# A change to a kernel

A Trainium2 kernel in Tile. Each change is traced through the code before it is run; then its result is given, and at the end why.

## The inputs

The reference program's inputs, by name, type and shape:

~~~text
x: float32 [2, 256, 64, 64]
L0_conv_gn_gamma: float32 [256]
L0_conv_gn_beta: float32 [256]
L0_conv_w_qkv: float32 [768, 256]
L0_conv_w_proj: float32 [256, 256]
L0_conv_b_proj: float32 [256]
L1_conv_W: float32 [256, 4]
L1_conv_b: float32 [256]
L2_conv_w1: float32 [64, 256]
L2_conv_bn1_g: float32 [64]
L2_conv_bn1_b: float32 [64]
L2_conv_bn1_m: float32 [64]
L2_conv_bn1_v: float32 [64]
L2_conv_woff: float32 [27, 64, 3, 3]
L2_conv_boff: float32 [27]
L2_conv_w2: float32 [64, 64, 3, 3]
L2_conv_dcn_b: float32 [64]
L2_conv_bn2_g: float32 [64]
L2_conv_bn2_b: float32 [64]
L2_conv_bn2_m: float32 [64]
L2_conv_bn2_v: float32 [64]
L2_conv_w3: float32 [256, 64]
L2_conv_bn3_g: float32 [256]
L2_conv_bn3_b: float32 [256]
L2_conv_bn3_m: float32 [256]
L2_conv_bn3_v: float32 [256]
L3_conv_gn1_g: float32 [256]
L3_conv_gn1_b: float32 [256]
L3_conv_dw1: float32 [256, 1, 7, 7]
L3_conv_pw1: float32 [18, 256, 1, 1]
L3_conv_pwb1: float32 [18]
L3_conv_w1: float32 [256, 256, 3, 3]
L3_conv_b1: float32 [256]
L3_conv_gn2_g: float32 [256]
L3_conv_gn2_b: float32 [256]
L3_conv_dw2: float32 [256, 1, 7, 7]
L3_conv_pw2: float32 [18, 256, 1, 1]
L3_conv_pwb2: float32 [18]
L3_conv_w2: float32 [256, 256, 3, 3]
L3_conv_b2: float32 [256]
~~~

## The kernel

This version passes the check below. Parts that the changes do not touch are left out, as marked.

~~~python
import heapq
import itertools
from collections import deque
from contextlib import ExitStack
import concourse.bass as bass
import concourse.tile as tile
from concourse import mybir
from concourse.bass_utils import run_bass_kernel_spmd
from concourse.masks import make_identity
F32 = mybir.dt.float32
BF16 = mybir.dt.bfloat16
I32 = mybir.dt.int32
# ... lines 13 to 15 left out
PSUM = bass.MemoryType.PSUM
DRAM = bass.MemoryType.DRAM
P = 128
B, C, H, W = 2, 256, 64, 64
HW = H * W
NB = HW // 512
CM = 64
K2 = 9
EPS = 1e-5
DWK = 7
EARLY = 2
GH, GW = H + 1, W + 2
# ... lines 28 to 30 left out
V_GN_G, V_GN_B, V_CB = (26, 32), (28, 34), (30, 36)
V_COLS = 38
class Bank:
# ... lines 34 to 38 left out
    def later(self, f):
        if self.put_off:
            self.late.append(f)
        else:
            f()
# ... lines 44 to 46 left out
class Net:
    def __init__(self, ctx, tc, a, out):
        self.tc, self.nc, self.a, self.out = tc, tc.nc, a, out
        nc = self.nc
        const = ctx.enter_context(tc.tile_pool(name="const", bufs=1))
        self.small = ctx.enter_context(tc.tile_pool(name="small", bufs=2))
        dram = ctx.enter_context(tc.tile_pool(name="dram", bufs=1, space=DRAM))
# ... lines 54 to 57 left out
        self.sel = const.tile([P, 32], F32, name="sel")
        self.shift = const.tile([P, DWK, 32], F32, name="shift")
        self.later = [(self.sel, a["sel"]), (self.shift, a["shift"])]
        self.img2, self.img3, self.x2d = [], [], []
        self.xn_d, self.xa_d = [], []
        for b in range(B):
            self.img2.append(dram.tile([GH * GW, 2 * CM], F32, name=f"img2_{b}"))
            self.img3.append(dram.tile([GH * GW, 2 * C], F32, name=f"img3_{b}"))
            self.x2d.append(dram.tile([C, HW], F32, name=f"x2d_{b}"))
            self.xn_d.append(dram.tile([C, HW], F32, name=f"xn_{b}"))
            self.xa_d.append(dram.tile([C, HW], F32, name=f"xa_{b}"))
# ... lines 69 to 142 left out
    def attention(self, bott):
        tc, nc, a = self.tc, self.nc, self.a
        with ExitStack() as ctx:
            wp = ctx.enter_context(tc.tile_pool(name="att_w", bufs=1))
            xp = ctx.enter_context(tc.tile_pool(name="att_x", bufs=4))
            qp = ctx.enter_context(tc.tile_pool(name="att_q", bufs=2))
            kp = ctx.enter_context(tc.tile_pool(name="att_k", bufs=5))
            vp = ctx.enter_context(tc.tile_pool(name="att_v", bufs=6))
            ep = ctx.enter_context(tc.tile_pool(name="att_e", bufs=4))
            etp = ctx.enter_context(tc.tile_pool(name="att_et", bufs=2))
            work = ctx.enter_context(tc.tile_pool(name="att_work", bufs=2))
            one = ctx.enter_context(tc.tile_pool(name="att_one", bufs=1))
            bt = bott.pools(ctx)
            psc = ctx.enter_context(tc.tile_pool(name="att_sc", bufs=2, space=PSUM))
# ... lines 157 to 160 left out
            def rows(t):
# ... lines 162 to 214 left out
            def make_q(u, i, x, dst):
# ... lines 216 to 225 left out
                def copy():
                    nc.scalar.mul(t, dst, 64**-0.5)
                    for j in range(2):
                        nc.sync.dma_start(s[halves[j], :], t[halves[1 - j], :])
# ... lines 230 to 256 left out
            def position_term(i):
                pt = psc.tile([P, 2, 512], F32, name="sc")
# ... lines 259 to 271 left out
            def begin():
# ... lines 273 to 279 left out
                xs = {}
# ... lines 281 to 283 left out
                for c in range(4):
# ... lines 285 to 289 left out
                    k[0].append(kp.tile([P, 2, 512], F32, name="k"))
# ... lines 291 to 295 left out
                    v[0].append(vp.tile([P, 8, P], F32, name="v"))
# ... lines 297 to 316 left out
            last = len(units) * per_unit
# ... lines 318 to 357 left out
            class Block:
# ... lines 359 to 400 left out
                def spread(self):
                    pt = ps([P, 512])[:64, :P]
# ... lines 403 to 408 left out
                    for h in range(2):
                        src = d[8 * h : 8 * h + 8].rearrange("(c t) q -> c (t q)", t=2)
# ... lines 411 to 426 left out
                def fetch(self):
# ... lines 428 to 430 left out
                    if hp == 0:
                        src = rows(Block.pos_d)[:, :, 512 * i : 512 * i + 512]
                        self.pos = one.tile([P, 2, 512], F32, name="pos")
                        nc.sync.dma_start(self.pos, src)
                def project(self, ob):
# ... lines 436 to 452 left out
                    if ob == 1:
                        nc.sync.dma_start(
                            rows(self.xa_d[b])[:, :, 512 * i : 512 * i + 512], self.res
                        )
                def second_layer(self):
                    bott.first(units[self.u][0], self.i // 2, self.res, bt, ps)
# ... lines 459 to 484 left out
            def exponentials(n, s):
# ... lines 486 to 488 left out
                nc.scalar.activation(
                    e.rearrange("p j n -> p (j n)"), s, AF.Exp,
                    bias=blk.low[:, g, c : c + 1], accum_out=blk.sum[:, g, c : c + 1],
                )
                return e
            def turn(e):
                out = [ptp.tile([P, 8, 64], F32, name="tt") for _ in range(2)]
                for m in range(8):
                    for half, pt in zip(halves, out):
                        nc.tensor.transpose(
                            pt[:, m, :],
# ... lines 500 to 503 left out
            def keep(n, pts, engine):
# ... lines 505 to 507 left out
                for j, pt in enumerate(pts):
                    at = P * t + 64 * j
                    dst = ets[n // 4][:, :, h, at : at + 64]
                    if j and (u < 2 or h == 0 or t):
                        if engine == "DVE":
                            nc.vector.tensor_copy(dst, pt)
                    elif engine == "ACT":
                        nc.scalar.copy(dst, pt)
            def attend(n):
                j, part = divmod(n, 4)
                u, i, c, _, _ = parts(4 * j)
                if part == 0:
                    now["av"] = pav.tile([P, 256], F32, name="av")
                for m in (2 * part, 2 * part + 1):
                    for h in range(2):
                        nc.tensor.matmul(
                            now["av"][halves[h], :],
                            lhsT=v[u][c][:, m, halves[h]],
                            rhs=ets[j][:, m, h, :],
                            start=(m == 0),
                            stop=(m == 7),
                        )
                if part == 3:
# ... lines 531 to 536 stand in the diff
            nc.gpsimd.memset(share, 0.0)
            ets, now = {}, {}
            back = []
            def background(count):
                for g in list(back):
                    while count:
                        r = next(g, None)
                        if r is None:
                            back.remove(g)
                            break
                        if not r:
                            break
# ... lines 549 to 553 left out
            while n < last + 4 or back or more or any(own.values()):
                u, d = divmod(n, per_unit)
                if d == 0 and u < len(units):
                    plan_unit(u)
                    if u == 0:
                        back.append(prepare(1))
                    if u == 1:
                        back.append(bott.before(0, bt, ps))
                    if u == 2:
                        back.append(first_batch())
                    if u == 3:
                        back.insert(0, bott.before(1, bt, ps))
                        back.append(self.early_samples(bott, bt, held, xp, vp, kp, ps))
                def small(at):
                    steps = own.pop(at, ())
# ... lines 569 to 572 left out
                if n - 1 in pts:
                    p = pts.pop(n - 1)
# ... lines 575 to 577 left out
                sc = [scores(m) for m in (n + 2, n + 3) if m < last]
                for m in range(len(sc)):
                    lowest(n + 2 + m, sc[m])
                if n < last:
                    p = turn(e.pop(n))
                    keep(n, p, "DVE")
                if sc:
                    e[n + 2] = exponentials(n + 2, sc[0])
                if n < last:
                    keep(n, p, "ACT")
                small(n)
                if 4 <= n < last + 4:
                    attend(n - 4)
                    attend(n - 3)
                small(n + 1)
                if n < last:
                    pts[n + 1] = turn(e.pop(n + 1))
                if sc:
# ... lines 596 to 602 stand in the diff
        nc = self.nc
        p = pool.tile([P, 4, K2, 2], F32, name="pos")
        off = pt[:, :, 0 : 2 * K2].rearrange("p j (k t) -> p j k t", t=2)
        nc.vector.tensor_tensor(p, off, base[:, 4 * i : 4 * i + 4], ALU.add)
        if mask:
            mk = pool.tile([P, 4, K2], F32, name="mask")
            nc.vector.tensor_scalar_max(mk, pt[:, :, 2 * K2 : 3 * K2], -87.0)
        yield False
        if mask:
            nc.scalar.activation(mk, mk, AF.Exp, scale=-1.0)
        nc.vector.tensor_scalar(p, p, float(H), -1.0, ALU.min, ALU.max)
        whole = pool.tile([P, 4, K2, 2], I32, name="whole")
        nc.vector.tensor_copy(whole, p)
        yield True
        f = pool.tile([P, 4, K2, 2], F32, name="floor")
        nc.vector.tensor_copy(f, whole)
        g = pool.tile([P, 4, K2, 2], F32, name="above")
        nc.vector.tensor_tensor(g, f, p, ALU.is_gt)
        yield False
        nc.vector.tensor_tensor(f, f, g, ALU.subtract)
        nc.vector.tensor_scalar_min(f, f, float(H - 1))
        w = pool.tile([P, 2, 4, K2, 2], F32, name="wt")
        nc.vector.tensor_tensor(w[:, 1], p, f, ALU.subtract)
        yield False
        nc.vector.tensor_scalar(w[:, 0], w[:, 1], -1.0, 1.0, ALU.mult, ALU.add)
        at = pool.tile([P, 4, K2], F32, name="at")
        nc.vector.scalar_tensor_tensor(
            at, f[:, :, :, 0], float(GW), f[:, :, :, 1], ALU.mult, ALU.add
        )
        nc.vector.tensor_scalar_add(idx, at, float(GW + 1))
        yield True
        if mask:
            nc.vector.tensor_scalar_add(mk, mk, 1.0)
            nc.vector.reciprocal(mk, mk)
            yield False
            for s in range(2):
                nc.vector.tensor_mul(w[:, s, :, :, 1], w[:, s, :, :, 1], mk)
            yield False
        for s in range(4):
            nc.vector.tensor_mul(w4[:, :, :, s], w[:, s % 2, :, :, 0], w[:, s // 2, :, :, 1])
        yield True
    def filters(self, wf, cb, dw, pw):
        T = DWK * DWK
        self.nc.vector.tensor_tensor(
            wf,
            dw[:, cb].unsqueeze(2).to_broadcast([P, T, 2 * K2]),
            pw[:, cb].unsqueeze(1).to_broadcast([P, T, 2 * K2]),
            ALU.mult,
        )
    def offsets(self, i, srcs, wt, bias, base, idx, w4, pool, wide, ps, odp=None, y0=0, later=lambda f: f()):
        nc, half, size = self.nc, DWK // 2, DWK
        m = size * 2 * K2
        pd = ps([P, 512])
        order = [half] + [t for t in range(size) if t != half]
        n = 0
        for s, src in enumerate(srcs):
            for t in order:
                y = 8 * i + t - half
                r0, r1 = max(0, -y), min(8, H - y)
                nc.tensor.matmul(
                    pd[:m, r0 * W : r1 * W],
                    lhsT=wt(s, t),
                    rhs=src[:, (y + r0 - y0) * W : (y + r1 - y0) * W],
# ... lines 666 to 670 left out
        later(
            lambda: nc.scalar.copy(
                wide[:m, :, half : half + W], pd[:m].rearrange("p (r w) -> p r w", w=W)
# ... lines 674 to 677 left out
        sums = pz.rearrange("p (r w) -> p r w", w=W)
        for t in range(size):
            g = t % 4
            nc.tensor.matmul(
                sums[32 * g : 32 * g + 32],
                lhsT=self.shift[:m, t, :],
                rhs=wide[:m, :, t : t + W],
# ... lines 685 to 688 left out
        od = odp() if odp else pool.tile([P, 512], F32, name="od")
        later(lambda: nc.scalar.activation(od, pz, AF.Identity, bias=bias))
        yield
        pt = ps([P, 4, 32])
        for j in range(4):
            nc.tensor.matmul(
                pt[:, j, :], lhsT=od[:, j * P : (j + 1) * P], rhs=self.sel, start=True, stop=True
            )
        yield "bank"
        for _ in self.corners(i, pt, False, base, idx, w4, pool):
            yield
    def gather(self, dst, img, idx):
        self.nc.gpsimd.indirect_dma_start(
            out=dst,
            out_offset=None,
            in_=img,
            in_offset=bass.IndirectOffsetOnAxis(ap=idx, axis=0),
        )
    class Bottleneck:
        GROUPS = [(0, 1), (2, 3), (4, 5), (6, 7), (8,)]
        CORNERS = NB + EARLY + 1
        def __init__(self, ctx, net):
            self.net = net
            nc, a, tc = net.nc, net.a, net.tc
# ... lines 713 to 718 stand in the diff
            self.woff = wp.tile([CM, K2, 32], F32, name="woff")
            self.w2 = wp.tile([P, 5, CM], F32, name="w2")
            self.w3 = wp.tile([CM, C], F32, name="w3")
            self.gmask = wp.tile([P, P], F32, name="gmask3")
            self.base = wp.tile([P, HW // P, K2, 2], F32, name="base")
            net.later += [
                (self.w1, a["bw1"]),
                (self.woff, a["woff"]),
                (self.w2[:, 0:4, :], a["bw2"][0:512].rearrange("(c p) o -> p c o", p=P)),
                (self.w2[0:64, 4, :], a["bw2"][512:576]),
                (self.w3, a["bw3"]),
                (self.gmask, a["gmask"][:, 1, :]),
                (self.base, a["base"]),
            ]
            self.stats = {}
            self.boff = wp.tile([P, 1], F32, name="boff")
            nc.vector.memset(self.boff, 0.0)
            nc.vector.tensor_copy(self.boff[32:64], net.vec[0:32, V_BOFF : V_BOFF + 1])
            self.od = wp.tile([P, 512], F32, name="bod")
            nc.gpsimd.memset(self.od, 0.0)
# ... lines 739 to 747 stand in the diff
            self.net.nc.sync.dma_start(
                t, src.rearrange("(cb p) n -> p cb n", p=P)[:, :, 512 * i : 512 * i + 512]
            )
            return t
        def first(self, b, i, x, pools, ps):
            net, nc, h = self.net, self.net.nc, self.h
            s, t = net.bn_s, net.bn_t
            def rows(i):
                if (b, i) not in h:
                    h[b, i] = pools["h"].tile([CM, 10 * W], F32, name="h")
                return h[b, i]
# ... lines 759 to 768 left out
            where = [(rows(i), 1, 0, 4), (rows(i), 5, 4, 4)]
            if i > 0:
                where.append((rows(i - 1), 9, 0, 1))
            if i < NB - 1:
                where.append((rows(i + 1), 0, 7, 1))
            def copy():
                for dst, r, r0, n in where:
                    p = slice(0, CM) if r0 < 4 else slice(CM, P)
                    r0 %= 4
                    nc.scalar.activation(
                        dst[:, r * W : (r + n) * W], pc[p, r0 * W : (r0 + n) * W], AF.Relu,
                        scale=s[p, 0:1], bias=t[p, 0:1],
                    )
            ps.later(copy)
            self.blocks[b] = i + 1
        def before(self, b, pools, ps):
            net, nc = self.net, self.net.nc
            work, h = pools["work"], self.h
            img = net.img2[b].rearrange("(y x) (s c) -> y x s c", x=GW, c=CM)
            def image(i):
                pt = ps([P, 4, CM])
                for j in range(4):
                    nc.tensor.transpose(
                        pt[:, j, :], h[b, i][:, W + j * P : W + j * P + P], net.ident[:CM, :CM]
                    )
                t = work.tile([P, 4, CM], F32, name="imgt")
                nc.vector.tensor_copy(t, pt)
                for r in range(2):
                    for s in range(2):
                        y0 = 8 * i + r + 1 - s
# ... lines 799 to 857 stand in the diff
            steps = []
            for i in range(NB):
                for g in range(5):
                    for j in range(4) if g < 4 else (0, 2):
                        steps.append((i, g, (j,) if g < 4 else (j, j + 1)))
            fours = {}
            def gather(n):
                if n < len(steps):
                    i, g, js = steps[n]
                    fours[n] = pools["g"].tile([P, 2, 4, CM], F32, name="bfour")
                    for m, (j, k) in enumerate((j, k) for j in js for k in self.GROUPS[g]):
                        net.gather(fours[n][:, m].rearrange("p s c -> p (s c)"), net.img2[b], self.idx[b, i][:, j, k : k + 1])
            def weigh(n):
                i, g, js = steps[n]
                four, ks = fours.pop(n), self.GROUPS[g]
                w = self.w4[b, i]
                w = w[:, js[0], ks[0] : ks[0] + 2, :] if g < 4 else w[:, js[0] : js[0] + 2, ks[0], :]
                nc.vector.tensor_tensor(
                    four, four, w.unsqueeze(3).to_broadcast([P, 2, 4, CM]), ALU.mult
                )
                return four
            def add(n, four, sampled):
                i, g, js = steps[n]
                engine = (nc.gpsimd, nc.vector)[b]
                sm = pools["s"].tile([P, 2, CM], F32, name="bsmp")
                engine.tensor_add(four[:, :, 0:2, :], four[:, :, 0:2, :], four[:, :, 2:4, :])
                engine.tensor_add(sm, four[:, :, 0, :], four[:, :, 1, :])
                if g < 4:
                    sampled.append(sm.rearrange("p n f -> p (n f)"))
                else:
                    sampled.extend(sm[:, m, :] for m in range(2))
            def transpose(g, sampled):
                n = CM * len(self.GROUPS[g])
                pt = ps([P, 512])
                for j, sm in enumerate(sampled):
                    nc.tensor.transpose(pt[:n, j * P : (j + 1) * P], sm[:, :n], net.ident)
                st = pools["t"].tile([P, 512], F32, name="bst")
                ps.later(lambda: nc.scalar.copy(st[:n], pt[:n]))
                return st
            def second(sts):
                out = ps([P, 256])
                for g, st in enumerate(sts):
# ... lines 900 to 908 left out
                h2 = pools["t"].tile([P, 512], F32, name="bst")[:CM]
                def copy():
                    for j in range(2):
                        p = slice(CM * j, CM * j + CM)
                        nc.scalar.activation(
                            h2[:, 256 * j : 256 * j + 256], out[p], AF.Relu,
                            scale=s[p, 1:2], bias=t[p, 1:2],
                        )
                ps.later(copy)
# ... lines 918 to 926 left out
            def fourth(i, ob, x):
                xs = x[:, ob, :]
                nc.vector.tensor_scalar(xs, xs, t[:, 2 + ob : 3 + ob], 0.0, ALU.add, ALU.max)
                nc.vector.bn_stats(self.stats[b][:, ob, i, :], xs)
            while b not in self.done:
                yield False
            self.stats[b] = net.norm_stats()
            ahead = self.ahead
            for n in range(ahead):
                gather(n)
                yield "a"
            sampled, todo, order = [], [], itertools.count()
            def later(n, f):
                heapq.heappush(todo, (n, next(order), f))
            for n, (i, g, js) in enumerate(steps):
# ... lines 942 to 945 left out
                four = weigh(n)
                yield "b"
                add(n, four, sampled)
# ... lines 949 to 953 left out
                later(n + 2, lambda g=g, sm=sampled, sts=sts: sts.append(transpose(g, sm)))
                sampled = []
                if g == 4:
                    del self.idx[b, i]
                    later(n + 3, lambda sts=sts, h2=h2: h2.append(second(sts)))
                    for ob in range(2):
                        def out(i=i, ob=ob, x=x):
                            fourth(i, ob, x)
                            if ob == 1:
                                dst = net.x2d[b].rearrange("(cb p) n -> p cb n", p=P)
                                nc.sync.dma_start(dst[:, :, 512 * i : 512 * i + 512], x)
                        later(
                            n + 5 + 2 * ob, lambda i=i, ob=ob, x=x, h2=h2: third(i, ob, h2[0], x)
                        )
                        later(n + 6 + 2 * ob, out)
            while todo:
                heapq.heappop(todo)[2]()
                yield "any"
    def early_image(self, bott, pools, ps):
        nc, x2d = self.nc, self.x2d[0]
        sc, sh = self.norm_scale(bott.stats[0], bott.gmask, V_GN_G[0], V_GN_B[0], ps)
        yield True
        v = self.img3[0].rearrange("(y x) (s c) -> y x s c", x=GW, c=C)
        ahead = bott.block(pools["x"], x2d, 0)
        for i in range(NB):
            x = ahead
            if i < NB - 1:
                ahead = bott.block(pools["x"], x2d, i + 1)
            for cb in range(2):
                nc.scalar.activation(
                    x[:, cb, :], x[:, cb, :], AF.Relu,
                    scale=sc[:, cb : cb + 1], bias=sh[:, cb : cb + 1],
                )
            dst = self.xn_d[0].rearrange("(cb p) n -> p cb n", p=P)
            nc.sync.dma_start(dst[:, :, 512 * i : 512 * i + 512], x)
            yield True
            for g in range(2):
                pt = ps([P, 2, C])
                for j in range(2):
                    px = (2 * g + j) * P
                    for cb in range(2):
                        nc.tensor.transpose(
                            pt[:, j, cb * P : cb * P + P], x[:, cb, px : px + P], self.ident
                        )
                t = pools["g"].tile([P, 2, 4, CM], F32, name="bfour")
                t = t.rearrange("p j s c -> p j (s c)")
                nc.vector.tensor_copy(t, pt)
                for r in range(2):
                    for s in range(2):
                        y0 = 8 * i + 4 * g + r + 1 - s
                        dst = v[y0 : y0 + 3 : 2, 1 : W + 1, s, :].rearrange("j x c -> x j c")
                        nc.sync.dma_start(dst, t[64 * r : 64 * r + 64])
                yield True
    def early_samples(self, bott, pools, held, xp, vp, kp, ps):
        nc, a = self.nc, self.a
        T, half = DWK * DWK, DWK // 2
        xs = [vp.tile([P, 8, P], F32, name="v").rearrange("p m c -> p (m c)") for _ in range(2)]
        src = self.xn_d[0].rearrange("(cb p) n -> p cb n", p=P)
        def rows(i):
            return max(0, 8 * i - half), min(H, 8 * i + 8 + half)
        def load(i):
            y0, y1 = rows(i)
            for cb in range(2):
                nc.sync.dma_start(xs[cb][:, : (y1 - y0) * W], src[:, cb, y0 * W : y1 * W])
        xbs = [xp.tile([P, 2, 512], F32, name="xb") for _ in range(4)]
        held.append(xbs.pop())
        t = pools["t"].tile([P, 512], F32, name="bst")
        dw = t[:, : 2 * T].rearrange("p (c t) -> p c t", c=2)
        pw = t[:, 2 * T : 2 * T + 4 * K2].rearrange("p (c o) -> p c o", c=2)
# ... lines 1023 to 1048 stand in the diff
            idx = bott.corner.tile([P, 4, K2], I32, name="bidx")
            w4 = self.early[i] = bott.corner.tile([P, 4, K2, 4], F32, name="bw4")
            steps = self.offsets(
                i, xs,
                lambda s, row: wf[s][:, DWK * row : DWK * row + DWK, :].rearrange(
                    "p t o -> p (t o)"
                ),
                self.vec[:, V_PWB : V_PWB + 1],
                bott.base, idx, w4, pools["work"], wide, ps,
                odp=lambda: pools["t"].tile([P, 512], F32, name="bst"), y0=rows(i)[0],
                later=ps.later,
            )
            mine = False
            for done in steps:
                if done == "bank":
                    continue
                while bott.lock and not mine:
                    yield False
                bott.lock = mine = True
                yield True
# ... lines 1069 to 1074 stand in the diff
    def deform(self, bott):
        tc, nc, a = self.tc, self.nc, self.a
        with ExitStack() as ctx:
            gp = ctx.enter_context(tc.tile_pool(name="df_g", bufs=10))
# ... lines 1079 to 1085 stand in the diff
            ptp = ctx.enter_context(tc.tile_pool(name="df_pt", bufs=2, space=PSUM))
            pop = ctx.enter_context(tc.tile_pool(name="df_po", bufs=1, space=PSUM))
            T = DWK * DWK
            ps = Bank(pmisc)
            def pd(shape):
                return pdw.tile(shape, F32, name="pd")
            x, stats = {}, dict(bott.stats)
            def load(b, src, pool):
                x[b] = pool.tile([P, 2, HW], F32, name=f"x{b}")
                src = src.rearrange("(cb p) n -> p cb n", p=P)
                for i in range(4):
                    cols = slice(1024 * i, 1024 * i + 1024)
                    queue = (nc.gpsimd, nc.sync)[b]
                    queue.dma_start(x[b][:, :, cols], src[:, :, cols])
            base = bott.base
            def offset_weights(l):
# ... lines 1102 to 1104 left out
                pw = wp.tile([P, 2, 2 * K2], F32, name="pw")
# ... lines 1106 to 1108 left out
                self.wf = wp.tile([P, 2, T, 2 * K2], F32, name="wf")
                for cb in range(2):
                    self.filters(self.wf[:, cb], cb, dw, pw)
                    yield
            wc = {}
            def conv_weight(l, k):
                src = a["dcw"][l].rearrange("(c p) o -> p c o", p=P)
                wc[k] = wp.tile([P, 2, C], F32, name=f"wc{k}")
                queue = (nc.gpsimd, nc.sync)[l]
                queue.dma_start(wc[k], src[:, 2 * k : 2 * k + 2, :])
            def image(b, l):
                if l == 0:
                    load(b, self.x2d[b], ctx.enter_context(tc.tile_pool(name="df_x1", bufs=1)))
                sc, sh = yield from self.norm_steps(
                    stats[b], bott.gmask, V_GN_G[l], V_GN_B[l], ps
                )
                yield
                v = self.img3[b].rearrange("(y x) (s c) -> y x s c", x=GW, c=C)
                for i in range(NB):
                    for cb in range(2):
                        xs = x[b][:, cb, 512 * i : 512 * i + 512]
                        nc.scalar.activation(
                            xs, xs, AF.Relu, scale=sc[:, cb : cb + 1], bias=sh[:, cb : cb + 1]
                        )
                        yield
                    t = work.tile([P, 4, C], F32, name="imgt")
                    for g in range(2):
                        pt = ps([P, 2, C])
                        for j in range(2):
                            px = (4 * i + g * 2 + j) * P
                            for cb in range(2):
                                nc.tensor.transpose(
                                    pt[:, j, cb * P : cb * P + P],
# ... lines 1142 to 1145 left out
                        nc.vector.tensor_copy(t[:, g * 2 : g * 2 + 2, :], pt)
                        if g == 1:
                            for r in range(2):
                                for s in range(2):
                                    y0 = 8 * i + r + 1 - s
                                    dst = v[y0 : y0 + 7 : 2, 1 : W + 1, s, :]
                                    nc.sync.dma_start(
                                        dst.rearrange("j x c -> x j c"),
# ... lines 1154 to 1156 left out
            IMAGE = 4 + 6 * NB + 1
            corners = {(0, 0, i): (None, w4) for i, w4 in self.early.items()}
            def offsets(b, l):
                if b == 0:
                    yield from offset_weights(l)
                wf = self.wf
                for i in range(EARLY if (b, l) == (0, 0) else 0, NB):
                    idx = cp.tile([P, 4, K2], I32, name="didx")
                    w4 = cp.tile([P, 4, K2, 4], F32, name="dw4")
                    corners[b, l, i] = idx, w4
                    yield from self.offsets(
                        i,
                        [x[b][:, cb, :] for cb in range(2)],
                        lambda s, row: wf[:, s, DWK * row : DWK * row + DWK, :].rearrange(
                            "p t o -> p (t o)"
                        ),
                        self.vec[:, V_PWB + l : V_PWB + l + 1],
                        base, idx, w4, work, ods[i % 2], pd,
                    )
# ... lines 1176 to 1183 left out
            fours, smps, pts, sts, outs, ress = {}, {}, {}, {}, {}, {}
# ... lines 1185 to 1188 left out
            def gather(s):
                if s < ALL:
                    n, i, k, j = parts(s)
                    b, l = layers[n]
                    fours[s] = gp.tile([P, 4, C], F32, name="four")
                    four = fours[s].rearrange("p s c -> p (s c)")
                    if n == 0 and i < EARLY:
                        queue = nc.gpsimd if s < AHEAD else nc.sync
                        m = 4 * k + j
                        queue.dma_start(four, self.samp_d[i][m * P : m * P + P, :])
                        return
                    idx = corners[b, l, i][0]
                    self.gather(four, self.img3[b], idx[:, j, k : k + 1])
            def weight(s, c):
                n, i, k, j = parts(s)
                w4 = corners[(*layers[n], i)][1]
                return w4[:, j, k, c : c + 1]
            def first(s):
                if s < ALL:
                    smps[s] = sp.tile([P, C], F32, name="smp")
                    nc.scalar.mul(smps[s], fours[s][:, 0], weight(s, 0))
            def others(s):
                if s < ALL:
                    four = fours.pop(s)
                    for c in range(1, 4):
                        nc.vector.scalar_tensor_tensor(
                            smps[s], four[:, c], weight(s, c), smps[s], ALU.mult, ALU.add
                        )
            def turn(s):
                if 0 <= s < ALL:
                    u, j = divmod(s, 4)
                    if j == 0:
                        pts[u] = ptp.tile([P, 2, 512], F32, name="pt")
                    smp = smps.pop(s)
# ... lines 1223 to 1228 left out
            def evacuate(u):
                if 0 <= 4 * u < ALL:
                    sts[u] = tp.tile([P, 2, 512], F32, name="st")
                    nc.scalar.copy(sts[u], pts.pop(u))
            def product(u, q, s):
                if not 0 <= 4 * u < ALL:
                    return
                n, i, k, _ = parts(4 * u)
                ob, c = divmod(q, 2)
                if k == 0 and c == 0:
                    outs[ob] = pop.tile([P, 512], F32, name=f"out{ob}")
                nc.tensor.matmul(
# ... lines 1241 to 1244 left out
                    stop=(k == K2 - 1 and c == 1),
                )
                if q == 3:
                    del sts[u]
                    if n == 1 and i == NB - 1:
                        conv_weight(1, k)
                if k == K2 - 1 and c == 1:
                    finish(n, i, ob, s)
            def finish(n, i, ob, s):
                b, l = layers[n]
                out = outs[ob]
                cols = slice(512 * i, 512 * i + 512)
                rows = slice(ob * P, ob * P + P)
                bias = self.vec[:, V_CB[l] + ob : V_CB[l] + ob + 1]
                if l == 0:
                    xs = x[b][:, ob, cols]
                    def first_layer():
                        nc.scalar.activation(xs, out, AF.Identity, bias=bias)
                    due.setdefault(s + 1, []).append(first_layer)
                    due.setdefault(s + 3, []).append(
                        lambda: nc.vector.bn_stats(stats[b][:, ob, i, :], xs)
                    )
                else:
                    res = work.tile([P, 512], F32, name="res")
                    nc.sync.dma_start(res, self.x2d[b][rows, cols])
                    def second_layer():
                        nc.vector.scalar_tensor_tensor(res, out, bias, res, ALU.add, ALU.add)
                        nc.sync.dma_start(self.out[b, rows, cols], res)
                    due.setdefault(s + 2, []).append(second_layer)
            class Side:
                def __init__(self, start, rate, steps, more=lambda s: 0):
                    self.start, self.rate, self.steps, self.count = start, rate, steps, 0
                    self.more = more
                def follow(self, s):
                    while self.steps and self.count < self.rate * (s - self.start) + self.more(s):
                        self.count += 1
                        try:
                            next(self.steps)
                        except StopIteration:
# ... lines 1284 to 1290 stand in the diff
            conv_weight(0, AHEAD)
            begun = offsets(0, 0)
            next(begun)
# ... lines 1294 to 1299 stand in the diff
            for s in range(ALL + 12):
                n = s // LAYER
                if s == LAYER:
                    stats[1] = self.norm_stats()
                gather(s + AHEAD)
                first(s + 1)
                others(s)
                if (s - 6) % 4 == 0:
                    evacuate((s - 6) // 4)
                product(*divmod(s - 7, 4), s)
# ... lines 1310 to 1315 stand in the diff
                        seconds = None
                        stats[1] = bott.stats[1]
                        inner.close()
                        images.append(Side(s, 0.9, image(*layers[1])))
                if s % LAYER == LAYER // 2 and 1 <= n < len(layers) - 1:
                    images.append(
                        Side(s, IMAGE / (LAYER // 2 - LEAD - 12), image(*layers[n + 1]))
                    )
                if s % LAYER == LAYER - LEAD - 8 and n + 1 < len(layers):
                    for o in images + offs:
                        for _ in o.steps or ():
                            pass
                    images, offs = [], []
                    offs.append(Side(s, OFFS / BLOCK, offsets(*layers[n + 1])))
                for o in images + offs:
                    o.follow(s)
    def run(self):
        with ExitStack() as ctx:
            bott = self.Bottleneck(ctx, self)
            engines = mybir.EngineType
            ctx.enter_context(
# ... lines 1337 to 1340 left out
            self.attention(bott)
            self.deform(bott)
def _layout(i):
# ... lines 1344 to 1351 left out
    for s in ("v", "g", "m", "b"):
        vec += [f"L2_conv_bn{n}_{s}" for n in (1, 2, 3)]
# ... lines 1354 to 1364 left out
    arrays = {
# ... lines 1366 to 1371 left out
        "woff": padded(i["L2_conv_woff"].reshape(27, CM, K2).transpose(1, 2, 0)),
# ... lines 1373 to 1375 left out
        "pw": np.stack(
            [blocks(i[f"L3_conv_pw{n}"].reshape(2 * K2, C).T) for n in (1, 2)]
# ... lines 1378 to 1384 left out
    row = one[:, None, None] - 2 * K2 * np.arange(DWK)[None, :, None]
    arrays["shift"] = ((row == np.arange(32)) & (row < 2 * K2)).astype(np.float32)
    arrays["sel"] = (one[:, None] % 32 == np.arange(32)[None, :]).astype(np.float32)
    tap = np.arange(K2)
    pixel = np.arange(HW // P)[None, :] * P + one[:, None]
    arrays["base"] = np.stack(
        [
            (pixel // W)[:, :, None] + tap // 3 - 1,
            (pixel % W)[:, :, None] + tap % 3 - 1,
# ... lines 1394 to 1416 left out
~~~

## The check

Each version is built for the chip and then run in the instruction-level simulator with its race detector on. The run must end, and the outputs must be finite and agree with the reference within bounds. A version can fail by a data race, a semaphore race, a deadlock, NaN or inf, wrong values, a read of memory that it has not written, or a refusal by the build. The simulator fills memory that was never written with NaN and refuses most reads of bytes that still belong to an earlier tile. Tile gives a tile its slot at its first write; tiles of one tag take their slots in the order in which the code first writes them, while other ready work may be reordered; a deadlock over slots is found when the kernel is built.

## Change 1, to the kernel above

~~~diff
--- before.py
+++ after.py
@@ -531,6 +531,7 @@
                     blocks[j // 4].product(c, now["av"])
                     del ets[j]
             def first_batch():
+                yield from bott.last(0, bt, ps)
                 yield from bott.conv(0, bt, ps)
                 yield from self.early_image(bott, bt, ps)
             share = one.tile([P, 64], F32, name="share")
@@ -596,7 +597,7 @@
                     e[n + 3] = exponentials(n + 3, sc[1])
                 if u or n % 8 == 0:
                     background(1)
-                for _ in range(1 + (n % 16 in (10, 14))):
+                for _ in range(1 + (n % 16 in (10, 12, 14))):
                     more = self.sample()
                 n += 2
     def corners(self, i, pt, mask, base, idx, w4, pool):
@@ -713,6 +714,10 @@
             wp = ctx.enter_context(tc.tile_pool(name="bt_w", bufs=1))
             self.corner = ctx.enter_context(tc.tile_pool(name="bt_c", bufs=self.CORNERS))
             self.idx, self.w4 = {}, {}
+            self.kept = {
+                n: ctx.enter_context(tc.tile_pool(name=f"bt_{n}", bufs=bufs))
+                for n, bufs in (("h", 3), ("work", 1))
+            }
             self.lock = False
             self.h, self.blocks, self.done = {}, [0] * B, set()
             self.w1 = wp.tile([P, 2, CM], F32, name="w1")
@@ -739,9 +744,9 @@
         def pools(self, ctx, gathers=5):
             self.ahead = gathers - 1
             tc = self.net.tc
-            return {
+            return self.kept | {
                 n: ctx.enter_context(tc.tile_pool(name=f"bt_{n}", bufs=bufs))
-                for n, bufs in (("g", gathers), ("s", 8), ("t", 6), ("h", 3), ("x", 2), ("work", 1))
+                for n, bufs in (("g", gathers), ("s", 8), ("t", 6), ("x", 2))
             }
         def block(self, pool, src, i):
             t = pool.tile([P, 2, 512], F32, name="bx")
@@ -799,59 +804,64 @@
                         dst = img[y0 : y0 + 7 : 2, 1 : W + 1, s, :].rearrange("j x c -> x j c")
                         queue = nc.scalar if b == 1 and i == NB - 1 and s else nc.sync
                         queue.dma_start(dst, t[64 * r : 64 * r + 64, :, :])
-            def offsets(i):
-                pd = ps([P, 512])
-                src = h.pop((b, i))
-                for n, t in enumerate((1, 0, 2)):
-                    y = 8 * i + t - 1
-                    r0, r1 = max(0, -y), min(8, H - y)
-                    nc.tensor.matmul(
-                        pd[:96, r0 * W : r1 * W],
-                        lhsT=self.woff[:, 3 * t : 3 * t + 3, :].rearrange("p t o -> p (t o)"),
-                        rhs=src[:, (t + r0) * W : (t + r1) * W],
-                        start=(n == 0),
-                        stop=(n == 2),
-                    )
-                rows, view = (v.rearrange("p (r w) -> p r w", w=W) for v in (pd, self.od))
-                def copy(ts):
-                    for t in ts:
-                        d = t - 1
-                        c0, c1 = max(0, -d), min(W, W - d)
-                        g = slice(32 * t, 32 * t + 32)
-                        dst, src = view[g, :, c0:c1], rows[g, :, c0 + d : c1 + d]
-                        if t == 2:
-                            nc.vector.tensor_scalar_add(dst, src, self.boff[g])
-                        else:
-                            nc.scalar.activation(dst, src, AF.Identity, bias=self.boff[g])
-                copy((2,))
-                ps.later(lambda: copy((0, 1)))
-                yield "any"
-                for _ in range((1, 6)[b]):
-                    yield False
-                while self.lock or len(self.idx) == self.CORNERS:
-                    yield False
-                self.lock = True
-                pt = ps([P, 4, 32])
-                for j in range(4):
-                    nc.tensor.matmul(
-                        pt[:, j, :], lhsT=self.od[:96, j * P : (j + 1) * P], rhs=net.sel[:96],
-                        start=True, stop=True,
-                    )
-                idx = self.idx[b, i] = self.corner.tile([P, 4, K2], I32, name="bidx")
-                w4 = self.w4[b, i] = self.corner.tile([P, 4, K2, 4], F32, name="bw4")
-                for _ in net.corners(i, pt, True, self.base, idx, w4, work):
-                    yield "any"
-                self.lock = False
             for i in range(NB):
                 while self.blocks[b] <= i:
                     yield False
                 yield False
                 image(i)
                 yield "any"
-                if i > 0:
-                    yield from offsets(i - 1)
-            yield from offsets(NB - 1)
+                if 0 < i < NB - 1:
+                    yield from self.offsets(b, i - 1, pools, ps)
             self.done.add(b)
+        def last(self, b, pools, ps):
+            while b not in self.done:
+                yield False
+            for i in (NB - 2, NB - 1):
+                yield from self.offsets(b, i, pools, ps)
+        def offsets(self, b, i, pools, ps):
+            net, nc, h, work = self.net, self.net.nc, self.h, pools["work"]
+            pd = ps([P, 512])
+            src = h.pop((b, i))
+            for n, t in enumerate((1, 0, 2)):
+                y = 8 * i + t - 1
+                r0, r1 = max(0, -y), min(8, H - y)
+                nc.tensor.matmul(
+                    pd[:96, r0 * W : r1 * W],
+                    lhsT=self.woff[:, 3 * t : 3 * t + 3, :].rearrange("p t o -> p (t o)"),
+                    rhs=src[:, (t + r0) * W : (t + r1) * W],
+                    start=(n == 0),
+                    stop=(n == 2),
+                )
+            rows, view = (v.rearrange("p (r w) -> p r w", w=W) for v in (pd, self.od))
+            def copy(ts):
+                for t in ts:
+                    d = t - 1
+                    c0, c1 = max(0, -d), min(W, W - d)
+                    g = slice(32 * t, 32 * t + 32)
+                    dst, src = view[g, :, c0:c1], rows[g, :, c0 + d : c1 + d]
+                    if t == 2:
+                        nc.vector.tensor_scalar_add(dst, src, self.boff[g])
+                    else:
+                        nc.scalar.activation(dst, src, AF.Identity, bias=self.boff[g])
+            copy((2,))
+            ps.later(lambda: copy((0, 1)))
+            yield "any"
+            for _ in range((1, 6)[b] if i < NB - 2 else 1):
+                yield False
+            while self.lock or len(self.idx) == self.CORNERS:
+                yield False
+            self.lock = True
+            pt = ps([P, 4, 32])
+            for j in range(4):
+                nc.tensor.matmul(
+                    pt[:, j, :], lhsT=self.od[:96, j * P : (j + 1) * P], rhs=net.sel[:96],
+                    start=True, stop=True,
+                )
+            idx = self.idx[b, i] = self.corner.tile([P, 4, K2], I32, name="bidx")
+            w4 = self.w4[b, i] = self.corner.tile([P, 4, K2, 4], F32, name="bw4")
+            for _ in net.corners(i, pt, True, self.base, idx, w4, work):
+                yield "any"
+            self.lock = False
         def conv(self, b, pools, ps):
             net, nc = self.net, self.net.nc
             s, t = net.bn_s, net.bn_t
@@ -1023,26 +1033,29 @@
         nc.sync.dma_start(dw, a["dw"][0])
         nc.sync.dma_start(pw, a["pw"][0])
         load(0)
-        wide = kp.tile([P, 2, 512], F32, name="k").rearrange("p u n -> p (u n)")
-        wide = wide[:, : 8 * (W + DWK - 1)].rearrange("p (r w) -> p r w", w=W + DWK - 1)
+        border = kp.tile([P, 2, 512], F32, name="k").rearrange("p u n -> p (u n)")
+        wide = border[:, : 8 * (W + DWK - 1)].rearrange("p (r w) -> p r w", w=W + DWK - 1)
         nc.gpsimd.memset(wide, 0.0)
         yield True
-        wf = []
+        wf, whole = [], xs + [border]
         for cb in range(2):
             t = pools["x"].tile([P, 2, 512], F32, name="bx").rearrange("p u n -> p (u n)")
+            whole.append(t)
             wf.append(t[:, : T * 2 * K2].rearrange("p (t o) -> p t o", o=2 * K2))
             self.filters(wf[cb], cb, dw, pw)
             yield True
-        fours = deque(x.rearrange("p u n -> p (u n)") for x in xbs)
+        free = deque(x.rearrange("p u n -> p (u n)") for x in xbs)
         gathers, stores = deque(), deque()
         def gather():
-            if len(stores) == 2 or not gathers and stores:
-                nc.sync.dma_start(*stores.popleft())
+            if len(stores) > 1 and len(free) < 3 or not gathers and stores:
+                dst, four = stores.popleft()
+                nc.sync.dma_start(dst, four)
+                free.append(four)
             if gathers:
                 dst, idx = gathers.popleft()
-                fours.rotate(1)
-                self.gather(fours[0], self.img3[0], idx)
-                stores.append((dst, fours[0]))
+                four = free.popleft()
+                self.gather(four, self.img3[0], idx)
+                stores.append((dst, four))
             return gathers or stores
         self.sample = gather
         for i in range(EARLY):
@@ -1069,6 +1082,8 @@
             bott.lock = False
             if i + 1 < EARLY:
                 load(i + 1)
+            if i + 1 == EARLY:
+                free.extend(whole)
             for m in range(4 * K2):
                 k, j = divmod(m, 4)
                 gathers.append((self.samp_d[i][m * P : m * P + P, :], idx[:, j, k : k + 1]))
@@ -1079,7 +1094,7 @@
             wp = ctx.enter_context(tc.tile_pool(name="df_w", bufs=1))
             work = ctx.enter_context(tc.tile_pool(name="df_work", bufs=2))
             cp = ctx.enter_context(tc.tile_pool(name="df_c", bufs=4))
-            sp = ctx.enter_context(tc.tile_pool(name="df_s", bufs=8))
+            sp = ctx.enter_context(tc.tile_pool(name="df_s", bufs=5))
             tp = ctx.enter_context(tc.tile_pool(name="df_t", bufs=2))
             pmisc = ctx.enter_context(tc.tile_pool(name="df_pm", bufs=1, space=PSUM))
             pdw = ctx.enter_context(tc.tile_pool(name="df_pd", bufs=1, space=PSUM))
@@ -1284,7 +1299,7 @@
                             self.steps = None
             OFFS = 24
             inner = ExitStack()
-            second = bott.conv(1, bott.pools(inner, 9), ps)
+            second = bott.conv(1, bott.pools(inner, 8), ps)
             for s in range(AHEAD):
                 gather(s)
                 conv_weight(0, s)
@@ -1294,6 +1309,7 @@
             load(0, self.xn_d[0], wp)
             offs = [Side(EARLY * BLOCK - LEAD - 6, OFFS / BLOCK, begun)]
             first(0)
+            last = Side(0, 1, bott.last(1, bott.kept, ps))
             seconds = Side(0, 0.9, second, lambda s: 2.5 * min(s, EARLY * BLOCK))
             stats[0] = self.norm_stats()
             images = []
@@ -1310,6 +1326,7 @@
                 turn(s - 2)
                 for f in due.pop(s, ()):
                     f()
+                last.follow(s)
                 if seconds:
                     seconds.follow(s)
                     if not seconds.steps:
~~~

### Trace

1. Hunks in order.
 - `first_batch` gains `yield from bott.last(0, bt, ps)` ahead of `conv(0)`.
 - The sampling rate adds phase 12 to `(10, 14)`.
 - Pools `bt_h` (3) and `bt_work` (1) move from `pools()` into `Bottleneck.__init__` as `self.kept`; `pools` returns `self.kept | {...}` with g, s, t, x.
 - `before` keeps images and offsets 0 to 5; new `last` does offsets 6 and 7; `offsets` becomes a method, touching `h`, `od`, `lock`, `bidx`, `bw4`, one PSUM bank from `ps`.
 - `early_samples`: `fours` ring becomes `free`; after the last early block the two `v` tiles, the `k` tile and the two `bx` tiles join it.
 - `deform`: `df_s` 8 to 5; `bott.pools(inner, 9)` to 8; `last = Side(0, 1, bott.last(1, bott.kept, ps))`, followed each `s` before `seconds`.

2. Coverage of the offsets. `if 0 < i < NB - 1` runs `offsets(i - 1)` for i = 1..6, that is blocks 0..5. `for i in (NB - 2, NB - 1)` runs 6 and 7. Every block has indices exactly once. Block 6 needs row 9 of `h[b, 6]`, written by `first(b, 7)`; `last` waits on `b not in self.done`, and `done` is set after i = 7 passed `self.blocks[b] <= i`. Names inside the method: `net, nc, h, work` bound on its first line, `self.woff`, `self.od`, `self.boff`, `self.base` are bottleneck members, `net.sel` and `net.corners` belong to the net. All resolve.

3. Could the three `h` slots deadlock now that 6 and 7 stay live? Batch 0: `first(6)` touches 5, 6, 7, three live; offsets(5) follows image(6) and pops 5; `first(7)` makes no new tile. Then 6 and 7 remain, two of three. `first(1, 0)` writes `h[1,0]` and `h[1,1]`, so it needs one of them back. The reader, `last(0)`, is started at u == 2, and `back.append(bott.before(0, bt, ps))` was queued at u == 1. `before(1)` joins at u == 3. The mapping of units to batches is left out, but `before` waits on `blocks[b]` and is queued at 1 and 3, which fits batch 1 being fed in unit 3. `last(0)` takes about 18 counted steps across unit 2, no more than the same blocks took inside `before(0)`. Its matmuls are therefore written before batch 1's first `h` tile. For batch 1, `h[1,6]` and `h[1,7]` are the last allocations of the tag; nobody waits for them, and `bt_h` lives in the outer `ctx`, so they survive attention's close.

4. Does `conv` meet an index that is missing? Batch 0: `first_batch` runs `last` to its end before `conv`. Batch 1: per block `last` yields once after the copies, once in the `else 1` loop, and seven times in `corners` with mask: 9, so 18 in all. `while self.steps and self.count < self.rate * (s - self.start)` gives none at s = 0, one per s afterwards; the last block's index is written by about s = 18. `seconds` gets at most 3.4 steps per s, about 62 yields by then; 7 go to the prefetch and at least two to each n, so n is at most about 28, prefetching up to 35. Block 6 begins at n = 6 × 18 = 108. The read is far behind the write in program order, and Tile adds the semaphore waits.

5. Corner slots, 11 of each tag. When deform starts, batch 1 holds 6 and early holds 2 (`self.early` keeps the weights for later). Two more makes 10. Batch 0's eight have had their last readers written. The guard `len(self.idx) == self.CORNERS` sees at most 8 keys there. No slot wait without a release appears.

6. Lock, `od` and `work` sharing. `od` is written before the lock is taken and read after it. Two offsets generators of the bottleneck overlapping would overwrite it. `last(0)` ends in unit 2 before `before(1)` starts; `last(1)` follows `before(1)`, because `done` gates it and the attention loop runs on `or back`. `early_samples` uses a different `od` and releases `bott.lock = False`. In deform, the net's own offsets take `df_work`, not `bt_work`, so the one-slot corner tags have one user. The tile `pt` is read only before the first yield of `corners`, so the one-bank `pmisc` is free when `conv` asks for it. `pd` is read by the copies; `Bank.__call__` is left out, but `conv` already hands `ps.later` copies to that same deform bank.

7. The `free` queue. First trips: free 3, stores 0; gather leaves 2/1; gather leaves 1/2; then `len(stores) > 1 and len(free) < 3` stores one, free 2, gathers, 1/2. With three buffers and stores at most 1, free is at least 2, so `popleft` never finds an empty queue. After `free.extend(whole)` there are eight; stores grow to 6 with free at 2, then store and gather alternate. With no gathers, `not gathers and stores` drains one per call, and `more` keeps the loop alive until both are empty. A buffer returns to `free` right after its store is issued: is the next gather into it ordered? Both are Tile accesses to the same tile, so the write waits for the store's completion.

8. Are the five added buffers still needed? `load(i + 1)` happens only for i = 0; the extend happens at i = 1, after `for done in steps` has finished, so matmuls on `xs`, `wide` and `wf` are all written earlier. Deferred copies into `wide` precede those matmuls. Shapes: `v` is 8 × 128 = 1024 elements, `k` 2 × 512, `bx` 2 × 512, equal to the `xb` width of 1024. `border` is zeroed over only 560 columns, yet each gather writes all 1024 before its store reads them. Any later claim on `bx`, `v` or `k`? `conv(0)` and `early_image` precede `early_samples` in `back`, and u = 3 is the last unit named.

9. Reduced counts. `df_s` at 5: in iteration s, `first(s + 1)` allocates while s-2, s-1, s are live; that is 4, and `turn(s - 2)` frees one. Gathers at 8: `ahead` is 7, so n to n+7 are live, exactly 8, and `add(n - 1)` has already been written. Both fit.

10. Space. `h` is 3 × 2560 = 7680 bytes and `work` about 3 KiB, now held throughout deform. Given back: 3 KiB of `smp`, 2 KiB of `bfour`, and any `h` and `work` space that `inner` had reserved. Later `df_x1` needs 32 KiB after `inner.close()`; the g, s, t and x tiles there came to 16 + 4 + 12 + 8 = 40 KiB, so that moment is not the peak. The deform total cannot be formed from the printed lines; the net growth is at most about 6 KiB.

11. Weighing. No race, missing write or slot cycle was found. The riskiest new access is the gather into the `xs`, `wf` and `border` tiles that block 1 has just used; it is closed by `if i + 1 == EARLY: free.extend(whole)` standing after the exhausted `steps` loop. The remaining doubts are a deform space total that is not visible, and slot timing in attention whose unit length is left out. The forecast is a pass.

Verdict before the run: it passes the check (chance of passing: 80 in 100).

### Result

The version passed the check. It also gave the right result on a Trainium2 chip.

## Why change 1 passed

A near version read memory that it had not written, or went out of bounds:

~~~text
RuntimeError: Attempt to read data for sbuf tensor h_16440 (id: 1046) accessed memory that's potentially conflicting with
  - h_13083 (line 762, 
~~~

From that version to this one:

~~~diff
--- before.py
+++ after.py
@@ -815,4 +815,6 @@
             self.done.add(b)
         def last(self, b, pools, ps):
+            while b not in self.done:
+                yield False
             for i in (NB - 2, NB - 1):
                 yield from self.offsets(b, i, pools, ps)
~~~

The weakest place is `first_batch`, queued at `u == 2`. `background` moves past a generator that yields a false value (`if not r: break`), and `before(0)` does so whenever it waits for a block or for the lock. `last(0)` can therefore get turns while `before(0)` is unfinished.

`while b not in self.done: yield False` holds `last` back until `before` reaches `self.done.add(b)`. That comes after `image(NB - 1)`, which needs `blocks[b]` to have passed block 7. By then row 9 of `h[b, 6]` has been written from block 7, and every row that `offsets` reads of the two tiles has been written; row 9 of `h[b, 7]` is never written and never read.

The near version lacks exactly these two lines. There `offsets` can run `h.pop((b, i))` on a tile whose rows are not all written, and a later `rows(i)` then makes a fresh, again partial tile. The message reports a read of one `h` tile meeting bytes of an earlier `h` tile, as a reused slot with unwritten rows would give. The likely reader is an `offsets` matmul; the message printed does not name the instruction.

The deciding rule comes from the statement of the check: most reads of bytes that still belong to an earlier tile are refused. In deform the same wait passes at once, since `before(1)` belongs to `back`, which the attention loop drains.

The trace in hindsight. The forecast was right. Step 2 decided it, by closing row 9 of `h[b, 6]` with the `done` wait.

Step 4 is false in "seven times in `corners` with mask: 9, so 18 in all": the printed masked path yields eight times, giving ten per block and 20 in all. At s = 20 `seconds` has at most 68 yields, and even one per n stays below 108, so the conclusion stands.

Step 10 is false in "at most about 6 KiB": after `inner.close()` the growth is 7680 + 3072 − 3072 = 7680 bytes.

Steps 3 and 6 guessed that `last(0)` ends within unit 2, though the unit's length is left out. Steps 4 and 9 leaned on left-out lines of `conv`. The pass settles the space and slot doubts of steps 10 and 11.

To carry over. When the tail of a generator moves into a second generator under a scheduler that skips one yielding False, check that the second waits for the first's completion flag before it pops or reads tiles that the first, or its producers, still fill.
